# A change to a kernel

A Trainium2 kernel in raw Bass. Each change is traced through the code before it is run; then its result is given, and at the end why.

## The inputs

From the reference program:

~~~python
kernel_name = 'mk_lm_tower_d2_tok_ids512_r4_0eac89'
~~~

The reference program's inputs, by name, type and shape:

~~~text
x: int32 [8, 1024]
L0_tok_bin_embeddings: float32 [51, 128]
L0_tok_w1: float32 [1, 128]
L0_tok_b1: float32 [128]
L0_tok_w2: float32 [128, 128]
L0_tok_b2: float32 [128]
L0_attn_ln1_g: float32 [128]
L0_attn_ln1_b: float32 [128]
L0_attn_ln2_g: float32 [128]
L0_attn_ln2_b: float32 [128]
L0_attn_time_decay: float32 [128]
L0_attn_tm_q: float32 [1, 1, 128]
L0_attn_tm_k: float32 [1, 1, 128]
L0_attn_tm_v: float32 [1, 1, 128]
L0_attn_tm_g: float32 [1, 1, 128]
L0_attn_Wq: float32 [128, 128]
L0_attn_Wk: float32 [128, 128]
L0_attn_Wv: float32 [128, 128]
L0_attn_Wg: float32 [128, 128]
L0_attn_Wo: float32 [128, 128]
L0_attn_rms_scale: float32 [128]
L0_attn_W1: float32 [512, 128]
L0_attn_W2: float32 [128, 512]
L0_ffn_Wr: float32 [128, 8]
L0_ffn_W1: float32 [8, 128, 512]
L0_ffn_b1: float32 [8, 512]
L0_ffn_W2: float32 [8, 512, 128]
L0_ffn_b2: float32 [8, 128]
L1_attn_Lambda_re: float32 [128, 64]
L1_attn_Lambda_im: float32 [128, 64]
L1_attn_P: float32 [128, 64, 2]
L1_attn_B: float32 [128, 64, 2]
L1_attn_C: float32 [128, 64, 2]
L1_attn_D: float32 [128]
L1_attn_log_step: float32 [128]
L1_ffn_gate_w: float32 [4, 128]
L1_ffn_thr_w: float32 [1, 128]
L1_ffn_fc1_w: float32 [4, 128, 128]
L1_ffn_lora_A: float32 [4, 128, 16]
L1_ffn_lora_B: float32 [4, 16, 128]
L1_ffn_fc2_w: float32 [4, 128, 128]
~~~

## The kernel

This version passes the check below. Parts that the changes do not touch are left out, as marked.

~~~python
import numpy as np
import concourse.bass as bass
from concourse import mybir
from contextlib import ExitStack
F32 = mybir.dt.float32
I32 = mybir.dt.int32
U32 = mybir.dt.uint32
ALU = mybir.AluOpType
ACT = mybir.ActivationFunctionType
AX = mybir.AxisListType
P = 128
BATCH, SEQ, D = 8, 1024, 128
TILES = SEQ // P
NT = BATCH * TILES
TOK = BATCH * SEQ
HALF = 512
BINS = 51
class Steps:
    def __init__(self, eng, sem, i=0, per=0):
        self.eng, self.sem, self.base, self.per, self.n = eng, sem, i * per, per, 0
# ... lines 21 to 39 left out
    def sem(self, name):
        self.sems.append(self.nc.alloc_semaphore(f"{self.tag}_{name}"))
        return self.sems[-1]
# ... lines 43 to 63 left out
def guess_root(nc, act, dst, var, s_out, s_act, n):
    nc.scalar.activation(dst[:, :], var[:, :], ACT.Ln).then_inc(s_act, 1)
    act.wait_ge(s_act, n + 1)
    nc.scalar.activation(dst[:, :], dst[:, :], ACT.Exp, scale=-0.5).then_inc(s_out, 1)
# ... lines 68 to 81 left out
def row_stats(nc, k, stats, mean, rstd, tag):
    with ExitStack() as ctx:
        m = Mem(nc, ctx, tag, k["banks"])
        var, sq = m.sb("var", [P, NT]), m.sb("sq", [P, NT])
        s_dve, s_var, s_guess, s_act = m.sem("dve"), m.sem("var"), m.sem("guess"), m.sem("act")
        with nc.Block() as block:
            @block.vector
            def _(dve):
                st = Steps(dve, s_dve)
                merge_stats(nc, st, stats[:, :, :], mean[:, :], sq[:, :], var[:, :]).then_inc(s_var, 1)
                dve.wait_ge(s_guess, 1)
                refine_root(nc, st, rstd, var, sq)
            @block.scalar
            def _(act):
                nc.scalar.preload_act_table_set("natural_log_exp_and_others")
                act.wait_ge(s_var, 1)
                guess_root(nc, act, rstd, var, s_guess, s_act, 0)
# ... lines 99 to 161 left out
def embed_tokens(nc, w, k, H, stats):
    with ExitStack() as ctx:
# ... lines 164 to 186 left out
        s_in, s_f, s_w, s_wc = m.sem("in"), m.sem("float"), m.sem("weights"), m.sem("wcopied")
        s_tok = [m.sem(f"tok{c}") for c in range(4)]
        (s_relu, s_sim, s_sub, s_exp, s_prob, s_pT, s_pTc, s_emb, s_out) = (m.sem(n) for n in (
# ... lines 190 to 192 left out
        with nc.Block() as block:
            @block.sync
            def _(sp):
# ... lines 196 to 200 left out
                for c in range(4):
                    part = slice(TOK // 4 * c, TOK // 4 * c + TOK // 4)
                    sp.dma_start(tok[:, part], x[:, part].broadcast_to([P, TOK // 4])).then_inc(s_tok[c], 16)
            @block.tensor
            def _(pe):
# ... lines 206 to 225 left out
                def embed(g, u):
                    pe.wait_ge(s_pTc, g + 1)
                    after(pe, s_out, g - 1)
# ... lines 229 to 242 left out
            def _(act):
                def relu(g, u):
                    after(act, s_sim, g - 1)
                    nc.scalar.activation(hT[u][:, :], tok[:, bass.ds(g * HALF, HALF)], ACT.Relu, bias=k["b1"], scale=w1[:, 0:1]).then_inc(s_relu, 1)
                def exponent(g, u):
                    act.wait_ge(s_sub, g + 1)
                    nc.scalar.activation(prob[u][:, :, 1:BINS], ex[u][:, :, 1:BINS], ACT.Exp).then_inc(s_exp, 1)
# ... lines 250 to 252 left out
                def keep(g, u):
                    act.wait_ge(s_emb, g + 1)
                    nc.scalar.copy(H[:, bass.ds(g * 4, 4), :], pe_[u][:, :].rearrange("p (s d) -> p s d", s=4)).then_inc(s_out, 1)
# ... lines 256 to 273 left out
            def _(dve):
# ... lines 275 to 306 left out
                def take_stats(g):
                    dve.wait_ge(s_out, g + 1)
# ... lines 309 to 334 left out
NEAR = LEVELS[-1]
# ... lines 336 to 347 left out
def double_stats(nc, k, stats, mean, rstd, rstd2):
    with ExitStack() as ctx:
        m = Mem(nc, ctx, "dst", k["banks"])
        var, sq, var2 = (m.sb(n, [P, NT]) for n in ("var", "sq", "var2"))
        s_dve, s_var, s_out = m.sem("dve"), m.sem("var"), m.sem("guess")
        s_act = m.sem("act")
        TT, TS = nc.vector.tensor_tensor, nc.vector.tensor_scalar
        with nc.Block() as block:
            @block.vector
            def _(dve):
# ... lines 358 to 366 left out
                dve.wait_ge(s_out, 1)
# ... lines 368 to 371 left out
                dve.wait_ge(s_out, 2)
# ... lines 373 to 375 left out
            def _(act):
                for j, dst in enumerate((rstd, rstd2)):
                    act.wait_ge(s_var, j + 1)
                    guess_root(nc, act, dst, var2, s_out, s_act, j)
def attention(nc, w, k, H, X2, mean, rstd, stats):
    with ExitStack() as ctx:
# ... lines 382 to 405 left out
        up, down = m.sb("up", [P, P + 1]), m.sb("down", [P, P + 1])
# ... lines 407 to 415 left out
        S = {n: m.sem(n) for n in (
            "in lam ready shift xn res turned hs diff mix proj projc xvc ss ssv root rms rb qn exp "
            "v vT g vc01 vc23 vc4 kt u Zs rzb nearp nearc vsb vTsb gsb vcsb ktsb qk kend kc qc qin near1 near23 um state rz rg "
            "scoreA scoreB maskA maskB maskC av att wo x2 dveM dveO dveC dveF").split()}
# ... lines 420 to 426 left out
        with nc.Block() as block:
            @block.sync
            def _(sp):
                for dst, src in ((see, "c_see"), (heads, "c_heads"), (pick, "c_pick"), (up, "c_up"), (down, "c_down")):
# ... lines 431 to 464 left out
            def _(act):
                def new_tokens(b, first):
                    if not first:
                        act.wait_ge(S["turned"], 2 * b)
                    for t in range(TILES):
                        n = b * TILES + t
                        ins = nc.scalar.activation(xn[:, t, :], H[:, n, :], ACT.Identity, bias=shift2[:, bass.ds(n, 1)], scale=rstd2[:, bass.ds(n, 1)])
                    ins.then_inc(S["xn"], 1)
                def residual(b):
                    for t in range(TILES):
                        n = b * TILES + t
                        ins = nc.scalar.activation(X2[:, n, :], H[:, n, :], ACT.Identity, bias=shift[:, bass.ds(n, 1)], scale=rstd[:, bass.ds(n, 1)])
                    ins.then_inc(S["res"], 1)
                def keep_turned(b):
                    for j in range(2):
                        act.wait_ge(S["turned"], 2 * b + j + 1)
                        nc.scalar.activation(hs[:, 1 + HALF * j:1 + HALF * j + HALF], PS[:, 4 + j, :], ACT.Identity,
                                             bias=k["ln1_b"], scale=k["ln1_g"]).then_inc(S["hs"], 1)
# ... lines 483 to 496 left out
                def exponential(b, j):
                    a = (q, kk)[j]
                    act.wait_ge(S["qn"], 4 * b + 2 * j + 2)
                    nc.scalar.activation(a[:, :], a[:, :], ACT.Exp, scale=k["rms"]).then_inc(S["exp"], 1)
                def operands(b, first, last):
# ... lines 502 to 510 left out
                    nc.scalar.activation(rg[:, :], two_banks(0), ACT.Tanh, scale=0.5).then_inc(S["gsb"], 1)
# ... lines 512 to 542 left out
                nc.scalar.activation(lnl[:, 1:2], lnl[:, 0:1], ACT.Exp).then_inc(S["lam"], 1)
                act.wait_ge(S["lam"], 3)
                act.wait_ge(S["in"], 80)
                nc.scalar.activation(pw[:, :], up[:, :], ACT.Exp, scale=lnl[:, 0:1])
                nc.scalar.activation(rpw[:, :], down[:, :], ACT.Exp, scale=lnl[:, 0:1]).then_inc(S["lam"], 1)
# ... lines 548 to 565 left out
            def _(pe):
# ... lines 567 to 609 left out
                def operands(b, first, last):
# ... lines 611 to 616 left out
                    for name, b0, Wn, x_ in (("vT", 6, "Wv", 2), ("g", 0, "Wg", 3)):
                        if name == "vT":
                            pe.wait_ge(S["qn"], 4 * b + 4)
                        elif not first:
# ... lines 621 to 693 left out
                def core(b, first, last):
                    pe.wait_ge(S["kc"], b + 1)
                    pe.wait_ge(S["qc"], b + 1)
                    for k_ in range(KS):
                        if k_ % 2:
                            pe.wait_ge(S["maskC"], KS // 2 * b + k_ // 2 + 1)
                        for name, hs_ in (("A", (0, 1)), ("B", (2, 3))):
                            if k_ and k_ % 2 == 0:
                                pe.wait_ge(S["mask" + name], KS // 2 * b + k_ // 2)
                            elif k_ == 0 and name == "B":
                                pe.wait_ge(S["um"], b + 1)
                            elif k_ == 0 and not last:
# ... lines 706 to 746 left out
            def _(dve):
                TT, TS, STT = nc.vector.tensor_tensor, nc.vector.tensor_scalar, nc.vector.scalar_tensor_tensor
                def mixed(b, j):
                    STT(out=xm[j][:, :], in0=dk[:, :], scalar=(k["tm_q"], k["tm_k"], k["tm_v"], k["tm_g"])[j], in1=hs[:, 0:SEQ],
# ... lines 751 to 781 left out
                pair = lambda d: STT(out=blocks_out(d), in0=blocks(q[:, :])[:, :, d:NEAR], scalar=pw[:, d:d + 1],
# ... lines 783 to 786 left out
                def operands(b, first, last):
# ... lines 788 to 792 left out
                    pair(1).then_inc(S["near1"], 1)
# ... lines 794 to 796 left out
                    pair(2)
                    pair(3).then_inc(S["near23"], 1)
# ... lines 799 to 817 left out
                    for n in range(1, TILES - 1):
                        ins = STT(out=state[:, n + 1, :], in0=state[:, n, :], scalar=pw[:, P:P + 1], in1=state[:, n + 1, :], op0=ALU.mult, op1=ALU.add)
# ... lines 820 to 833 left out
                def gate(b):
                    dve.wait_ge(S["rzb"], b + 1)
                    dve.wait_ge(S["gsb"], b + 1)
                    STT(out=rg[:, :], in0=rg[:, :], scalar=1.0, in1=two_banks(6), op0=ALU.add, op1=ALU.mult).then_inc(S["rg"], 1)
# ... lines 838 to 868 left out
                STT(out=shift[:, :], in0=mean[:, :], scalar=-1.0, in1=rstd[:, :], op0=ALU.mult, op1=ALU.mult)
                STT(out=shift2[:, :], in0=mean[:, :], scalar=-1.0, in1=rstd2[:, :], op0=ALU.mult, op1=ALU.mult).then_inc(S["shift"], 1)
# ... lines 871 to 895 left out
EXPERTS, FF, CAP = 8, 512, 1024
NBLK = CAP // P
ROW = P + EXPERTS
def mlp(nc, w, k, H, X2, mean, rstd, stats, acc, load_next, next_loads):
    with ExitStack() as ctx:
# ... lines 901 to 907 left out
        s_xn, s_turned, s_h, s_up, s_gelu, s_down, s_out = (m.sem(n) for n in ("xn", "turned", "h", "up", "gelu", "down", "out"))
# ... lines 909 to 914 left out
        with nc.Block() as block:
            @block.sync
            def _(sp):
                load_next(sp, s_next)
                for g, u, first, last, lead in pairs(sp, G):
                    sp.wait_ge(s_out, g + 1)
# ... lines 921 to 925 left out
            def _(dve):
# ... lines 927 to 933 left out
                def add(g, u):
# ... lines 935 to 938 left out
                    nc.vector.tensor_tensor(H[:, c, :], H[:, c, :], po[u][:, :, :], ALU.add).then_inc(s_out, 1)
                    dve.wait_ge(s_out, g + 1)
# ... lines 941 to 951 left out
            def _(act):
                def keep_turned(g, u):
                    act.wait_ge(s_turned, g + 1)
                    nc.scalar.activation(hT[u][:, :], pt[:, :], ACT.Identity, bias=k["ln2_b"], scale=k["ln2_g"]).then_inc(s_h, 1)
# ... lines 956 to 963 left out
            def _(pe):
# ... lines 965 to 975 left out
                def down(g, u):
                    pe.wait_ge(s_gelu, 4 * g + 4)
                    after(pe, s_out, g - 1)
                    for t in range(4):
                        for f in range(4):
                            ins = nc.tensor.matmul(po[u][:, t, :], hid[u][:, f, P * t:P * t + P], k["W2T"][:, f, :],
                                                   start=(f == 0), stop=(f == 3), skip_group_check=True)
                    ins.then_inc(s_down, 1)
                turn(0, 0)
                for g, u, first, last, lead in pairs(pe, G):
# ... lines 986 to 988 left out
                    if not first:
                        down(g - 1, 1 - u)
                down(G - 1, 1)
def moe_tables():
    n = np.arange(P)
    same = (n[:, None] % EXPERTS == n[None, :] % EXPERTS).astype(np.float32)
    ahead = same * (n[:, None] // EXPERTS < n[None, :] // EXPERTS)
# ... lines 996 to 1002 left out
def route_buffers(m):
    return {"lists": m.sb("lists", [P, EXPERTS, NBLK], U32), "part16": m.sb("part16", [P, EXPERTS, NT], BF16),
            "blk16": m.sb("blk16", [P, EXPERTS, NT], BF16), "iota16": m.sb("iota16", [P, P, SPAN], BF16),
            "iota8": m.sb("iota8", [P, NBLK, NT], BF16), "ids16": m.sb("ids16", [P, NT], BF16), "ids": m.sb("ids", [P, 2 * NT]),
            "b1": m.sb("b1", [P, EXPERTS * 4])}
def moe_logits(nc, w, k, H, mean, rstd, rows, rt, ssm):
    with ExitStack() as ctx:
        m = Mem(nc, ctx, "rl", k["banks"])
        XN = 4
        Wr, iota = m.sb("Wr", [P, EXPERTS]), m.sb("iota", [P, P])
        Wsel = m.sb("Wsel", [P, 4, 4 * EXPERTS])
        b1r = m.sb("b1r", [EXPERTS * 4, P])
# ... lines 1015 to 1024 left out
        with nc.Block() as block:
# ... lines 1026 to 1037 left out
            def _(dve):
# ... lines 1039 to 1050 left out
                for j in range(4):
                    ins = nc.vector.tensor_copy(Wsel[:, j, EXPERTS * j:EXPERTS * j + EXPERTS], Wr[:, :])
# ... lines 1053 to 1058 left out
                nc.vector.tensor_copy(rt["b1"][:, :], pb1[:, 0:EXPERTS * 4])
# ... lines 1060 to 1070 left out
                nc.scalar.copy(rt["iota8"][:, :, :], spread(iota[:, 0:NBLK], NT))
                nc.scalar.copy(rt["ids16"][:, :], rt["ids"][:, 0:NT])
            @block.tensor
            def _(pe):
                def turn(g):
                    pe.wait_ge(s_xn, g + 1)
                    after(pe, s_xT, g - 1)
                    for t in range(4):
                        ins = nc.tensor.transpose(pt[g % 2][:, P * t:P * t + P], xn[g % XN][:, t, :], k["ident"][:, :])
                    ins.then_inc(s_turned, 1)
                def logits(g):
                    pe.wait_ge(s_xT, g + 1)
                    quadrant = slice(4 * EXPERTS * (g // 4), 4 * EXPERTS * (g // 4) + 4 * EXPERTS)
                    nc.tensor.matmul(pl[quadrant, :], Wsel[:, g % 4, :], xT[g % 2][:, :], start=(g % 4 == 0), stop=(g % 4 == 3)).then_inc(s_lg, 1)
                turn(0)
                pe.wait_ge(s_wsel, 2)
                pe.wait_ge(s_in, 64)
                nc.tensor.transpose(pb1[:, 0:EXPERTS * 4], b1r[:, :], k["ident"][0:EXPERTS * 4, 0:EXPERTS * 4]).then_inc(s_b1, 1)
                for g in range(GROUPS):
                    if g + 1 < GROUPS:
                        turn(g + 1)
                    logits(g)
                aside_pe(pe)
def moe_select(nc, w, k, rows, rt, ssm, HX, LM):
    with ExitStack() as ctx:
        m = Mem(nc, ctx, "rs", k["banks"])
# ... lines 1097 to 1102 stand in the diff
        mask, eq, scan = m.sb("mask", [P, HALF]), m.sb("eq", [P, HALF]), m.sb("scan", [P, HALF])
        posi, parti = m.sb("posi", [P, EXPERTS, NT], I32), m.sb("parti", [P, EXPERTS, NT], I32)
        blki = m.sb("blki", [P, EXPERTS, NT], I32)
        one = lambda n, dt=F32: m.sb(n, [P, 1], dt)
        mx, mxb, rsum, inv, cnt, clt, ceq, lim, off1 = (one(n) for n in "mx mxb rsum inv cnt clt ceq lim off1".split())
        mx8, mxr = m.sb("mx8", [1, EXPERTS]), m.sb("mxr", [1, P // EXPERTS, EXPERTS])
        cand, bit, take = one("cand", I32), one("bit", I32), one("take", I32)
        ROUNDS = 32
        bits = m.sb("bits", [P, ROUNDS + 2], I32)
        pl, pa, pt, pc = m.ps(), m.ps(), m.ps(), m.ps()
        ps = [m.ps((P, LQ, 64)) for u in range(4)]
        two = lambda n: [m.sem(f"{n}{u}") for u in range(2)]
# ... lines 1115 to 1121 stand in the diff
        TT, TS, STT = nc.vector.tensor_tensor, nc.vector.tensor_scalar, nc.vector.scalar_tensor_tensor
        ITERS = MODES // 4
        by_tile = lambda t: t.rearrange("p (c g e) -> p g c e", c=4, e=EXPERTS)
        with nc.Block() as block:
            @block.sync
            def _(sp):
                sp.dma_start(same[:, :], w["c_same"]).then_inc(s_in, 16)
                sp.dma_start(ahead[:, :], w["c_ahead"]).then_inc(s_in, 16)
                sp.wait_ge(s_prob, 1)
                sp.dma_start(rows_v[:, :, P:ROW], prob[:, :, :]).then_inc(s_in, 16)
                sp.wait_ge(s_in, 48)
            @block.tensor
            def _(pe):
                pe.wait_ge(s_dve, 1)
                nc.tensor.transpose(pa[0:1, 0:P], mx[:, :], k["ident"][:, :]).then_inc(s_pe, 1)
                pe.wait_ge(s_dve, 3)
                nc.tensor.matmul(pa[:, P:P + 4], mxr[:, :, :].rearrange("p a b -> p (a b)"), k["ones"][0:1, 0:4],
                                 start=True, stop=True).then_inc(s_pe, 1)
                pe.wait_ge(s_in, 32)
                pe.wait_ge(s_act, 1)
                nc.tensor.matmul(pa[:, 0:1], same[:, :], rsum[:, :], start=True, stop=True).then_inc(s_pe, 1)
                pe.wait_ge(s_dve, 7)
                for c in range(4):
# ... lines 1145 to 1151 stand in the diff
                                               start=True, stop=True, skip_group_check=True)
                    ins.then_inc(s_S[u], 1)
                def count(r):
                    pe.wait_ge(s_cnt, r + 1)
                    nc.tensor.matmul(pc[:, 0:1], same[:, :], cnt[:, :], start=True, stop=True).then_inc(s_mask, 1)
                for i in passes(pe, ITERS):
                    for v in range(2):
                        count(2 * i + v)
                        sums(i, 2 * v)
                        sums(i, 2 * v + 1)
                pe.wait_ge(s_dve2, 2)
                nc.tensor.matmul(pa[:, 0:1], same[:, :], clt[:, :], start=True, stop=False)
                nc.tensor.matmul(pa[:, 0:1], ahead[:, :], ceq[:, :], start=False, stop=True).then_inc(s_pe2, 1)
                pe.wait_ge(s_dve2, 7)
                nc.tensor.matmul(pa[:, 0:1], ahead[:, :], scan[:, HALF - 1:HALF], start=True, stop=True).then_inc(s_pe2, 1)
                pe.wait_ge(s_dve2, 9)
                for c in range(4):
                    ins = nc.tensor.transpose(pt[:, P * c:P * c + P], eq[:, P * c:P * c + P], k["ident"][:, :])
                ins.then_inc(s_pe2, 1)
            @block.scalar
            def _(act):
                nc.scalar.preload_act_table_set("natural_log_exp_and_others")
                act.wait_ge(s_dve, 5)
                nc.scalar.activation(expo[:, :], below[:, :], ACT.Exp, scale=-1.0, accum_out=rsum[:, :]).then_inc(s_act, 1)
                def keep_sums(i):
                    for u in (2, 3):
                        act.wait_ge(s_S[u], i + 1)
                        nc.scalar.copy(SS[:, :, i * 4 + u, :], ps[u][:, :, :]).then_inc(s_Sc[u], 1)
                for i in passes(act, ITERS):
                    first = isinstance(i, int)
# ... lines 1182 to 1201 stand in the diff
            @block.vector
            def _(dve):
                st = Steps(dve, s_dve)
                st.link(nc.vector.tensor_reduce(mx[:, :], pl[:, :], AX.X, ALU.max))
                for r in range(ROUNDS + 2):
                    nc.vector.memset(bits[:, r:r + 1], 1 << (ROUNDS - 1 - r) if 0 < r < ROUNDS else 0)
                nc.vector.memset(cand[:, :], 0)
                dve.wait_ge(s_pe, 1)
                st.link(nc.vector.tensor_reduce(mx8[:, :], pa[0:1, 0:P].rearrange("p (g e) -> p e g", e=EXPERTS), AX.X, ALU.max))
                st.link(nc.vector.tensor_copy(mxr[:, :, :], mx8[:, :].unsqueeze(1).broadcast_to([1, P // EXPERTS, EXPERTS])))
                dve.wait_ge(s_pe, 2)
                st.link(nc.vector.tensor_copy(mxb[:, :], pa[:, P:P + 1]))
                st.link(TS(below[:, :], pl[:, :], -1.0, mxb[:, 0:1], ALU.mult, ALU.add))
                def share():
                    dve.wait_ge(s_pe, 3)
                    st.link(nc.vector.reciprocal(inv[:, :], pa[:, 0:1]))
                    st.link(TS(expo[:, :], expo[:, :], inv[:, 0:1], None, ALU.mult))
                def test(r):
                    nc.vector.tensor_scalar(junk[:, :], below[:, :], cand[:, :].bitcast(F32), None, ALU.is_lt, ALU.add,
                                            accum_out=cnt[:, :]).then_inc(s_cnt, 1)
                    nc.vector.tensor_tensor(take[:, :], cand[:, :], bits[:, bass.ds(r + 1, 1)], ALU.bitwise_or)
                def decide(s2, r):
                    dve.wait_ge(s_mask, r + 1)
                    s2.link(STT(out=bit[:, :], in0=pc[:, 0:1], scalar=float(CAP), in1=bits[:, bass.ds(r, 1)], op0=ALU.is_ge, op1=ALU.mult))
                    s2.link(TT(cand[:, :], take[:, :], bit[:, :], ALU.bitwise_xor))
                share()
                for i in passes(dve, ITERS):
                    s5, s2 = Steps(dve, s_dve5, i, 2), Steps(dve, s_dve3, i, 4)
                    for v in range(2):
                        pair = (2 * v, 2 * v + 1)
                        r = 2 * i + v
                        test(r)
                        dve.wait_ge(s_guess[v], i + 1)
# ... lines 1235 to 1242 stand in the diff
                                nc.vector.tensor_copy(SS[:, :, i * 4 + u, :], ps[u][:, :, :]).then_inc(s_Sc[u], 1)
                        decide(s2, r)
                    s5.close()
                    s2.close()
                T = cand[:, :].bitcast(F32)
                s6 = Steps(dve, s_dve2)
                s6.link(TS(mask[:, :], below[:, :], T, None, ALU.is_lt, ALU.add, accum_out=clt[:, :]))
                s6.link(TS(eq[:, :], below[:, :], T, None, ALU.is_equal, ALU.add, accum_out=ceq[:, :]))
                s6.link(nc.vector.tensor_tensor_scan(scan[:, :], k["ones"][:, 0:1].broadcast_to([P, HALF]), eq[:, :], 0.0, ALU.mult, ALU.add))
                dve.wait_ge(s_pe2, 1)
                s6.link(TS(lim[:, :], pa[:, 0:1], -1.0, float(CAP), ALU.mult, ALU.add))
                s6.link(STT(out=eq[:, :], in0=scan[:, :], scalar=lim[:, 0:1], in1=eq[:, :], op0=ALU.is_le, op1=ALU.mult))
                s6.link(TT(mask[:, :], mask[:, :], eq[:, :], ALU.add))
                s6.link(nc.vector.tensor_tensor_scan(scan[:, :], k["ones"][:, 0:1].broadcast_to([P, HALF]), mask[:, :], 0.0, ALU.mult, ALU.add))
                TS(junk[:, :], mask[:, :], -65536.0, 65535.0, ALU.mult, ALU.add)
                dve.wait_ge(s_pe2, 2)
                s6.link(nc.vector.tensor_copy(off1[:, :], pa[:, 0:1]))
                s6.link(STT(out=eq[:, :], in0=scan[:, :], scalar=off1[:, 0:1], in1=junk[:, :], op0=ALU.add, op1=ALU.add))
                dve.wait_ge(s_pe2, 3)
                for e in range(EXPERTS):
                    ins = nc.vector.tensor_copy(posi[:, e, :].rearrange("p (g c) -> p g c", c=4), by_tile(pt[:, :])[:, :, :, e])
                s6.link(ins)
                TS(parti[:, :, :], posi[:, :, :], P - 1, None, ALU.bitwise_and)
                s6.link(TS(blki[:, :, :], posi[:, :, :], 7, None, ALU.logical_shift_right))
                nc.vector.tensor_copy(rt["part16"][:, :, :], parti[:, :, :])
# ... lines 1268 to 1275 left out
def moe_experts(nc, w, k, rows, acc, rt, y, s_scatter, ssm, HX, LM, fwds, Kt, odd, KA, KB, dc, H, stats, done, outer):
# ... lines 1277 to 1281 left out
    with ExitStack() as ctx:
        m = Mem(nc, ctx, "ex", k["banks"])
        two = lambda n: [m.sem(f"{n}{u}") for u in range(2)]
# ... lines 1285 to 1297 left out
        s_w, s_gather = two("w"), two("gather")
        s_turned, s_selT, s_up, s_gelu, s_down, s_out, s_wt, s_b2 = (m.sem(n) for n in (
            "turned", "selT", "up", "gelu", "down", "out", "wt", "b2"))
        s_oneb, s_rhs, s_onep, s_oused, s_half, s_list, s_blk = (m.sem(n) for n in ("oneb", "rhs", "onep", "oused", "half", "list", "blk"))
        W1_d, W2_d = w["L0_ffn_W1"], w["L0_ffn_W2"]
        combine = ssm_combine(nc, ssm, HX, LM, m, done["k"])
        folds = [hid[0][:, :, :].rearrange("p f (a x) -> p (f a) x", a=2)[:, j, :] for j in range(8)] + \
                [selT[0][:, 2 * P * j:2 * P * j + 2 * P] for j in range(2)]
        spectrum_pe, spectrum_act, spectrum_fold, spectrum_keep = ssm_spectrum(
            nc, ssm, Kt, odd, waves, fwds, KA, KB, dc, m, dict(zip(FOLDS, folds)), pt[0], pt[1], pf + [pid], done)
# ... lines 1308 to 1311 left out
        PARTS = (1, 1, 1, 2, 4, 4, 3, 0)
        AHEAD = 3
        with nc.Block() as block:
            @block.sync
            def _(sp):
                for e in range(EXPERTS):
# ... lines 1318 to 1324 left out
                for u in range(2):
                    sp.wait_ge(s_w[u], 48 * EXPERTS // 2)
                sp.wait_ge(s_oused, CH * EXPERTS)
                for s, n in enumerate(("kcos", "ksin")):
                    sp.dma_start(waves[:, s, :, :], w["c_" + n]).then_inc(done["waves"], 16)
                sp.wait_ge(done["k"], 2)
                sp.dma_start(fwds, w["c_fwd"]).then_inc(done["fwd"], 16)
                sp.wait_ge(s_scatter[1], ADDS * EXPERTS // 2)
# ... lines 1333 to 1337 left out
            def _(pool):
# ... lines 1339 to 1345 left out
                for e in range(EXPERTS):
                    if e + 2 < EXPERTS:
# ... lines 1348 to 1350 left out
                    pool.wait_ge(s_out, 2 * e + 2)
                    add_rows(nc, pool, e, acc, lists, y, s_scatter)
            @block.vector
            def _(dve):
                def places(e):
                    u = e % 2
                    after(dve, s_oused, CH * (e - 1))
                    nc.vector.tensor_tensor(rhs[u][:, NBLK:2 * NBLK, :], iota8[:, :, :], blk16[:, e, :].unsqueeze(1).broadcast_to([P, NBLK, NT]),
                                            ALU.is_equal).then_inc(s_oneb, 1)
                    for c in range(CH):
                        after(dve, s_oused, CH * (e - 1) + c + 1)
                        nc.vector.tensor_tensor(onep[c], iota16[:, :, :], part16[:, e, SPAN * c:SPAN * c + SPAN].unsqueeze(1).broadcast_to([P, P, SPAN]),
                                                ALU.is_equal).then_inc(s_onep, 1)
                        if c == 0:
                            dve.wait_ge(s_oneb, e + 1)
                            nc.vector.tensor_tensor(rhs[u][:, 0:NBLK, :], rhs[u][:, NBLK:2 * NBLK, :], ids16[:, :].unsqueeze(1).broadcast_to([P, NBLK, NT]),
                                                    ALU.mult).then_inc(s_blk, 1)
                            dve.wait_ge(s_blk, e + 1)
                            nc.vector.tensor_scalar(rhs[u][:, NBLK:2 * NBLK, :], rhs[u][:, NBLK:2 * NBLK, :], ids[:, NT:NT + 1], None, ALU.mult).then_inc(s_rhs, 1)
                def take_list(e):
                    dve.wait_ge(s_oused, CH * e + CH)
                    nc.vector.tensor_copy(half_id[:, :], pid[:, 0:2 * NBLK]).then_inc(s_half, 1)
                    dve.wait_ge(s_half, e + 1)
                    nc.vector.scalar_tensor_tensor(out=lists[:, e, :], in0=half_id[:, 0:NBLK], scalar=float(P), in1=half_id[:, NBLK:2 * NBLK],
                                                   op0=ALU.mult, op1=ALU.add).then_inc(s_list, 1)
                def weights(e):
                    dve.wait_ge(s_gather[e % 2], (e // 2 + 1) * ADDS)
                    nc.vector.tensor_copy(wt[e % 2][:, :], sel[e % 2][:, :, P + e]).then_inc(s_wt, 1)
                places(0)
                for u in range(2):
                    ins = nc.vector.memset(b2[u][:, :], 0.0)
                ins.then_inc(s_b2, 1)
                for e in range(AHEAD):
                    take_list(e)
                    places(e + 1)
                weights(0)
                part = 0
# ... lines 1388 to 1404 stand in the diff
                        dve.wait_ge(s_down, 2 * e + h + 1)
                        for t in range(4):
# ... lines 1407 to 1412 stand in the diff
                        nc.vector.bn_stats(stats[:, n, :], H[:, n, :])
                stk = spectrum_fold(dve)
                chunk_stats(0)
                chunk_stats(1)
                spectrum_keep(dve, stk)
                chunk_stats(2)
                chunk_stats(3)
            @block.scalar
            def _(act):
                def keep_turned(e):
                    for h in range(2):
                        act.wait_ge(s_turned, 2 * e + h + 1)
                        nc.scalar.copy(selT[h][:, :], pt[h][:, :]).then_inc(s_selT, 1)
                keep_turned(0)
                for e in range(EXPERTS):
                    for h in range(2):
                        for f in range(4):
                            j = 8 * e + 4 * h + f
                            act.wait_ge(s_up, j + 1)
                            nc.scalar.activation(hid[h][:, f, :], pf[j % 3][:, :], ACT.Gelu, bias=b1[:, 4 * e + f:4 * e + f + 1]).then_inc(s_gelu, 1)
                    if e + 1 < EXPERTS:
                        keep_turned(e + 1)
                nc.scalar.preload_act_table_set("natural_log_exp_and_others")
                spectrum_act(act)
            @block.tensor
            def _(pe):
# ... lines 1439 to 1452 left out
                        for t in range(4):
                            ins = nc.tensor.transpose(pt[h][:, P * t:P * t + P], sel[e % 2][:, 4 * h + t, 0:P], k["ident"][:, :])
                        ins.then_inc(s_turned, 1)
                def up(e):
                    u = e % 2
                    pe.wait_ge(s_w[u], 48 * (e // 2 + 1))
                    for h in range(2):
                        pe.wait_ge(s_selT, 2 * e + h + 1)
                        for f in range(4):
                            j = 8 * e + 4 * h + f
                            after(pe, s_gelu, j - 2)
                            nc.tensor.matmul(pf[j % 3][:, :], W1[u][:, P * f:P * f + P], selT[h][:, :], start=True, stop=True).then_inc(s_up, 1)
                def down(e):
                    u = e % 2
                    for h in range(2):
                        pe.wait_ge(s_gelu, 8 * e + 4 * h + 4)
                        after(pe, s_out, 2 * e + h - 1)
                        for t in range(4):
                            for f in range(4):
                                nc.tensor.matmul(po[h][:, t, :], hid[h][:, f, P * t:P * t + P], W2[u][:, f, :],
                                                 start=(f == 0), stop=False, skip_group_check=True)
                            ins = nc.tensor.matmul(po[h][:, t, :], k["row0"][:, :], b2[u][:, :], start=False, stop=True, skip_group_check=True)
                        ins.then_inc(s_down, 1)
                for e in range(AHEAD):
                    find(e)
# ... lines 1478 to 1488 stand in the diff
    return m.sb("raw", [P, 6, P]), m.sb("Ar", [P, FEXP, LORA])
FFN_LOADS = 16 * (FEXP + 4)
def load_ffn_inputs(sp, w, raw, Ar, s_in):
    for e in range(FEXP):
        sp.dma_start(raw[:, e, :], w["L1_ffn_fc2_w"][e]).then_inc(s_in, 16)
    sp.dma_start(raw[0:FEXP * LORA, 4, :], w["L1_ffn_lora_B"].rearrange("e r o -> (e r) o")).then_inc(s_in, 16)
    sp.dma_start(raw[0:FEXP, 5, :], w["L1_ffn_gate_w"]).then_inc(s_in, 16)
    sp.dma_start(raw[FEXP:FEXP + 1, 5, :], w["L1_ffn_thr_w"]).then_inc(s_in, 16)
    sp.dma_start(Ar[:, :, :], w["L1_ffn_lora_A"].rearrange("e h r -> h e r")).then_inc(s_in, 16)
def ffn(nc, w, k, H, mean, rstd, out, raw, Ar):
    with ExitStack() as ctx:
        m = Mem(nc, ctx, "ff", k["banks"])
        two = lambda n: [m.sem(f"{n}{u}") for u in range(2)]
        ER = FEXP * SLOT
        gw = m.sb("gw", [P, P])
        A, BT, fc2T = m.sb("A", [P, FEXP, SLOT]), m.sb("BT", [P, FEXP, SLOT]), m.sb("fc2T", [P, FEXP, P])
        M = m.sb("M", [ER, D])
        xn = [m.sb(f"xn{u}", [P, 4, P]) for u in range(2)]
        xT = [m.sb(f"xT{u}", [P, HALF]) for u in range(2)]
        hid = [m.sb(f"hid{u}", [P, FEXP, HALF]) for u in range(2)]
        lg = [m.sb(f"lg{u}", [P, 4, 8]) for u in range(2)]
        ex = [m.sb(f"ex{u}", [P, 4, FEXP]) for u in range(2)]
        sg = [m.sb(f"sg{u}", [P, 4]) for u in range(2)]
        t4 = [m.sb(f"t4{u}", [P, 4]) for u in range(2)]
        wide = [m.sb(f"wide{u}", [P, 4, ER]) for u in range(2)]
# ... lines 1514 to 1521 left out
        s_store = two("store")
# ... lines 1523 to 1548 left out
        with nc.Block() as block:
            @block.vector
            def _(dve):
# ... lines 1552 to 1565 left out
                def weigh(g, u):
                    st = Steps(dve, s_dve2, g, 8)
                    TT, TS = nc.vector.tensor_tensor, nc.vector.tensor_scalar
# ... lines 1569 to 1613 left out
            def _(act):
# ... lines 1615 to 1621 left out
                def exponent(g, u):
                    act.wait_ge(s_gatec, g + 1)
                    after(act, s_wide, g - 1)
                    nc.scalar.activation(ex[u][:, :, :], lg[u][:, :, 0:FEXP], ACT.Exp)
                    nc.scalar.activation(sg[u][:, :], lg[u][:, :, FEXP:FEXP + 1].rearrange("p a b -> p (a b)"), ACT.Tanh, scale=0.5).then_inc(s_exp, 1)
# ... lines 1627 to 1768 left out
def ssm_weights(nc, k, b, m, bank_a, bank_b):
# ... lines 1770 to 1777 left out
    TT, MUL = nc.vector.tensor_tensor, ALU.mult
# ... lines 1779 to 1793 left out
    def on_act(act):
        act.wait_ge(s_dve, 1)
        nc.scalar.activation(rsT[:, :], rsT[:, :], ACT.Exp).then_inc(s_act, 1)
    def on_dve_first(dve):
        st = Steps(dve, s_dve)
# ... lines 1799 to 1811 left out
        st.link(nc.vector.scalar_tensor_tensor(out=mi[:, :], in0=lr[:, :], scalar=2.0, in1=li[:, :], op0=MUL, op1=MUL))
# ... lines 1813 to 1843 left out
def ssm_combine(nc, b, HX, LM, m, s_k):
# ... lines 1845 to 1848 left out
    KP = [LM[:, u, :, :].rearrange("p (a b) (c d) -> p a b c d", a=2, c=4) for u in range(2)]
    tmp = [LM[:, 2 + j // 4, j % 4, :].rearrange("p (u a b) -> p u a b", u=2, a=2) for j in range(8)]
    TT, MUL = nc.vector.tensor_tensor, ALU.mult
    STT = nc.vector.scalar_tensor_tensor
# ... lines 1853 to 1863 left out
    def combine(dve, st, v, part):
        pair = [(u, 2 * v + u) for u in range(2)]
        if part == 0:
            for u, q in pair:
                sums = lambda kk: SS[:, q, :, :].rearrange("p n (a s) -> p (n a) s", a=2)[:, :, 8 * kk:8 * kk + 8]
                STT(out=A[u], in0=sums(0), scalar=T2(q), in1=sums(1), op0=MUL, op1=ALU.add)
                ins = STT(out=B[u], in0=sums(2), scalar=T2(q), in1=sums(3), op0=MUL, op1=ALU.add)
            st.link(ins)
        if part in (1, 2):
            u, q = pair[part - 1]
            pick = lambda X, c: X[u].rearrange("p h (v c) -> p v c h", c=2)[:, :, c, :]
            STT(out=KP[u][:, 0, 0], in0=pick(B, 1), scalar=NT_(q), in1=pick(A, 0), op0=MUL, op1=ALU.add)
            STT(out=KP[u][:, 0, 1], in0=pick(B, 0), scalar=T(q), in1=pick(A, 1), op0=MUL, op1=ALU.add)
            STT(out=KP[u][:, 1, 0], in0=pick(B, 1), scalar=T(q), in1=pick(A, 0), op0=MUL, op1=ALU.add)
            st.link(STT(out=KP[u][:, 1, 1], in0=pick(B, 0), scalar=NT_(q), in1=pick(A, 1), op0=MUL, op1=ALU.add))
        if part == 3:
# ... lines 1880 to 1886 left out
        if part == 4:
# ... lines 1888 to 1893 left out
        if part == 5:
# ... lines 1895 to 1897 left out
        if part == 6:
# ... lines 1899 to 1902 left out
        if part == 7:
# ... lines 1904 to 1911 left out
            for u, q in pair:
                out = lambda c: PQ[:, q, c, :].rearrange("p (a n) -> p a n", a=2)
                STT(out=out(0), in0=unpair(a0[:, u, 1, :]), scalar=NT_(q), in1=unpair(a0[:, u, 0, :]), op0=MUL, op1=ALU.add)
                ins = STT(out=out(1), in0=unpair(a0[:, u, 0, :]), scalar=T(q), in1=unpair(a0[:, u, 1, :]), op0=MUL, op1=ALU.add)
            ins.then_inc(s_k, 1)
            dve.wait_ge(s_k, v + 1)
    return combine
FOLDS = "s02 d02 s13 d13 f0 f4 r1 n1 r3 n3".split()
def split_rows(nc, Y, x, nb, st):
    TT, STT, MUL, ADD, SUB = nc.vector.tensor_tensor, nc.vector.scalar_tensor_tensor, ALU.mult, ALU.add, ALU.subtract
# ... lines 1922 to 1924 left out
    TT(y["s13"], x(1), x(3), ADD)
    st.link(TT(y["d13"], x(1), x(3), SUB))
    TT(y["f0"], y["s02"], y["s13"], ADD)
    TT(y["f4"], y["s02"], y["s13"], SUB)
    STT(out=y["r1"], in0=y["d13"], scalar=C8, in1=x(0), op0=MUL, op1=ADD)
    STT(out=y["r3"], in0=y["d13"], scalar=-C8, in1=x(0), op0=MUL, op1=ADD)
    STT(out=y["n1"], in0=y["s13"], scalar=C8, in1=x(2), op0=MUL, op1=ADD)
    return STT(out=y["n3"], in0=y["s13"], scalar=C8, in1=x(2), op0=MUL, op1=SUB)
def forward_parts(nc, at, fwd, Y, c, dst, nb):
    inputs = {0: ("f0", None), 1: ("f4", None), 2: ("r1", "n1"), 3: ("r1", "n1"), 4: ("d02", "d13"), 5: ("d02", "d13"),
              6: ("r3", "n3"), 7: ("r3", "n3")}
    a, b = inputs[c]
    terms = [(0, a), (1, b)] if b else [(0, a)]
    for part in range(2):
        n = 0
        for h in range(2):
            for j, name in terms:
                ins = nc.tensor.matmul(dst(part), fwd(at[c, h] + part + j), Y[name][:, h * nb * P:(h + 1) * nb * P],
                                       start=(n == 0), stop=(n == 2 * len(terms) - 1), skip_group_check=True)
                n += 1
    return ins
def ssm_spectrum(nc, b, Kt, odd, waves, fwds, KA, KB, dc, m, Y, pc, pd, pz, done):
    Drow, alt, PQ, p512 = (b[n] for n in ("Drow", "alt", "PQ", "p512"))
    at, NM = matrix_at()
    fwd = lambda n: fwds[:, n, :]
    spectrum_part = lambda c, part: pz[2 * part + c // 4][:, P * (c % 4):P * (c % 4) + P]
    s_pe, s_dve, s_kf, s_f, s_ka = (m.sem(n) for n in ("spe", "sdve", "kf", "f", "ka"))
    def on_pe(pe):
        pe.wait_ge(done["waves"], 32)
        for v in range(2):
            for t in range(4):
                c = slice(P * t, P * t + P)
                dst = (pc, pd)[v][:, c]
                for q in (2 * v, 2 * v + 1):
                    nc.tensor.matmul(dst, waves[:, 0, q, c], PQ[:, q, 0, :], start=(q == 2 * v), stop=False, skip_group_check=True)
                    ins = nc.tensor.matmul(dst, waves[:, 1, q, c], PQ[:, q, 1, :], start=False, stop=(q == 3), skip_group_check=True)
                if v == 0:
                    nc.tensor.matmul(dst, alt[:, :], p512[:, :], start=False, stop=True, skip_group_check=True)
        ins.then_inc(s_pe, 1)
        pe.wait_ge(done["fwd"], 16)
        pe.wait_ge(s_kf, 1)
        for c in range(NF):
            ins = forward_parts(nc, at, fwd, Y, c, lambda p_: spectrum_part(c, p_), 1)
        ins.then_inc(s_f, 1)
    def on_act(act):
        act.wait_ge(s_f, 1)
        for c in range(NF):
            for j in range(2 if c else 1):
                ins = nc.scalar.copy(KA[:, c, j, :], spectrum_part(c, 0))
        ins.then_inc(s_ka, 1)
    def fold(dve):
        st = Steps(dve, s_dve)
        st.link(nc.vector.memset(dc[:, :], 1.0))
        st.link(nc.vector.memset(dc[0:1, :], 0.0))
        dve.wait_ge(s_pe, 1)
        st.link(nc.vector.tensor_copy(odd, pd[:, :]))
        TT = nc.vector.tensor_tensor
        TT(Kt[:, 0:4, :].rearrange("p a b -> p (a b)"), pc[:, :], odd, ALU.add)
# ... lines 1983 to 1995 left out
def ssm_convolve(nc, w, k, H, X2, mean, rstd, KA, KB, stats, fwds, load_next, next_loads):
    with ExitStack() as ctx:
# ... lines 1998 to 2016 left out
        TT, MUL, ADD, SUB = nc.vector.tensor_tensor, ALU.mult, ALU.add, ALU.subtract
        STT = nc.vector.scalar_tensor_tensor
# ... lines 2019 to 2021 left out
        with nc.Block() as block:
# ... lines 2023 to 2029 left out
            def _(pe):
                def back(i):
                    pe.wait_ge(s_prod, NF * i + NF)
                    for j, (cs_, kind) in enumerate(results):
                        if j >= 4:
                            pe.wait_ge(s_zc, 8 * i + j - 3)
                        elif not isinstance(i, int):
# ... lines 2037 to 2045 left out
                def spectrum(i):
                    pe.wait_ge(s_y, i + 1)
                    for c in range(NF):
                        if c >= 4:
                            pe.wait_ge(s_used, NF * i + c - 3)
                        elif not isinstance(i, int):
# ... lines 2052 to 2077 left out
            def _(dve):
# ... lines 2079 to 2091 left out
                def products(i, c):
# ... lines 2093 to 2095 left out
                    elif not isinstance(i, int):
# ... lines 2097 to 2101 left out
                def outputs(i, part, s3):
# ... lines 2103 to 2105 left out
                    if part == 0:
# ... lines 2107 to 2109 left out
                    if part == 1:
# ... lines 2111 to 2113 left out
                    if part == 2:
# ... lines 2115 to 2119 left out
                    if part == 3:
# ... lines 2121 to 2124 left out
                    if part == 4:
# ... lines 2126 to 2129 left out
                    if part == 5:
                        STT(out=y2, in0=r3, scalar=C8, in1=y2, op0=MUL, op1=ADD)
                        s3.link(STT(out=y6, in0=i3, scalar=-C8, in1=y6, op0=MUL, op1=ADD))
                    if part in (6, 7):
                        for j in (0, 1) if part == 6 else (2, 3):
# ... lines 2135 to 2138 left out
                        if part == 7:
# ... lines 2140 to 2157 left out
def tower(nc, w, out):
# ... lines 2159 to 2161 left out
    with ExitStack() as ctx:
        m = Mem(nc, ctx, "all")
        k = constants(nc, m)
        HX = m.sb("HX", [P, 2 * NT, D])
# ... lines 2166 to 2173 left out
        LM = m.sb("LM", [P, 4, 4, HALF])
        flat = LM[:, :, :, :].rearrange("p a b c -> p (a b c)")
# ... lines 2176 to 2181 left out
        with ExitStack() as ctx2:
# ... lines 2183 to 2192 left out
            moe_select(nc, w, k, rows, rt, ssm, HX, LM)
            fin = Mem(nc, ctx2, "fin")
            done = {n: fin.sem(n) for n in ("k", "waves", "fwd")}
            moe_experts(nc, w, k, rows, acc, rt, y, s_scatter, ssm, HX, LM, fwds, Kt, odd, KA, KB, dc, H, stats, done, ctx2)
# ... lines 2197 to 2216 left out
~~~

## The check

Each version is built for the chip and then run in the instruction-level simulator with its race detector on. The run must end, and the outputs must be finite and agree with the reference within bounds. A version can fail by a data race, a semaphore race, a deadlock, NaN or inf, wrong values, a read of memory that it has not written, or a refusal by the build. The simulator fills memory that was never written with NaN and refuses most reads of bytes that still belong to an earlier tile.

## Change 1, to the kernel above

~~~diff
--- before.py
+++ after.py
@@ -1097,6 +1097,7 @@
         mr, q2, W2, tau2 = (ssm[n] for n in ("mr", "q2", "W2", "tau2"))
         SS = HX[:, :, :].rearrange("p a b -> p (a b)").rearrange("p (q i s) -> p q i s", q=LQ, i=64)
         sqr, guess, R = ([LM[:, j, u, :] for u in range(4)] for j in range(3))
+        sqr2, guess2, R2 = ([LM[:, j, 2 * v:2 * v + 2, :].rearrange("p u t -> p (u t)") for v in range(2)] for j in range(3))
         same, ahead = m.sb("same", [P, P]), m.sb("ahead", [P, P])
         below, expo, junk = m.sb("below", [P, HALF]), m.sb("expo", [P, HALF]), m.sb("junk", [P, HALF])
         prob = m.sb("prob", [P, NT, EXPERTS])
@@ -1115,7 +1116,7 @@
         s_in, s_pe, s_dve, s_act, s_probT, s_prob, s_dve2, s_pe2, s_pos = (m.sem(n) for n in (
             "in", "pe", "dve", "act", "probT", "prob", "dve2", "pe2", "pos"))
         s_cnt, s_mask, s_cand, s_dve3 = m.sem("cnt"), m.sem("mask"), m.sem("cand"), m.sem("dve3")
-        s_guess, s_R = two("guess"), [m.sem(f"R{u}") for u in range(4)]
+        s_guess, s_R = two("guess"), two("R")
         s_S, s_Sc = ([m.sem(f"{n}{u}") for u in range(4)] for n in ("S", "Sc"))
         s_act2, s_dve5 = m.sem("act2"), m.sem("dve5")
         rows_v = rows.rearrange("(n p) c -> p n c", p=P)
@@ -1145,7 +1146,7 @@
                     ins = nc.tensor.transpose(pt[:, P * c:P * c + P], expo[:, P * c:P * c + P], k["ident"][:, :])
                 ins.then_inc(s_probT, 1)
                 def sums(i, u):
-                    pe.wait_ge(s_R[u], i + 1)
+                    pe.wait_ge(s_R[u // 2], i + 1)
                     pe.wait_ge(s_Sc[u], i)
                     for q in range(LQ):
                         ins = nc.tensor.matmul(ps[u][:, q, :], R[u][:, P * q:P * q + P], W2[:, i * 4 + u, :, :].rearrange("p a b -> p (a b)"),
@@ -1182,20 +1183,18 @@
                     st = Steps(act, s_act2, i, 4)
                     for v in range(2):
                         pair = (2 * v, 2 * v + 1)
+                        act.wait_ge(s_R[v], i)
                         for u in pair:
-                            act.wait_ge(s_R[u], i)
                             ins = nc.scalar.activation(sqr[u], tau2[:, :], ACT.Square, bias=mr[:, bass.ds(i * 4 + u, 1)])
                         st.link(ins)
                         for u in pair:
                             ins = nc.scalar.activation(guess[u], sqr[u], ACT.Ln, bias=q2[:, bass.ds(i * 4 + u, 1)])
                         st.link(ins)
-                        for u in pair:
-                            ins = nc.scalar.activation(guess[u], guess[u], ACT.Exp, scale=-1.0)
-                        ins.then_inc(s_guess[v], 1)
+                        nc.scalar.activation(guess2[v], guess2[v], ACT.Exp, scale=-1.0).then_inc(s_guess[v], 1)
                         if v == 0 and first:
                             act.wait_ge(s_probT, 1)
                             nc.scalar.copy(prob[:, :, :].rearrange("p (g c) e -> p g c e", c=4), by_tile(pt[:, :])).then_inc(s_prob, 1)
-                        elif v == 0:
+                        elif v == 1 and not first:
                             keep_sums(i - 1)
                     st.close()
                 keep_sums(ITERS - 1)
@@ -1235,8 +1234,7 @@
                         for u in pair:
                             ins = STT(out=sqr[u], in0=sqr[u], scalar=q2[:, bass.ds(i * 4 + u, 1)], in1=guess[u], op0=ALU.add, op1=ALU.mult)
                         s5.link(ins)
-                        for u in pair:
-                            STT(out=R[u], in0=sqr[u], scalar=-2.0, in1=guess[u], op0=ALU.add, op1=ALU.mult).then_inc(s_R[u], 1)
+                        STT(out=R2[v], in0=sqr2[v], scalar=-2.0, in1=guess2[v], op0=ALU.add, op1=ALU.mult).then_inc(s_R[v], 1)
                         if v:
                             for u in (0, 1):
                                 dve.wait_ge(s_S[u], i + 1)
@@ -1388,17 +1386,6 @@
                 st = Steps(dve, m.sem("combine"))
                 for e in range(EXPERTS):
                     u = e % 2
-                    if e + AHEAD < EXPERTS:
-                        take_list(e + AHEAD)
-                    if e + AHEAD + 1 < EXPERTS:
-                        places(e + AHEAD + 1)
-                    for j in range(PARTS[e]):
-                        combine(dve, st, part // 8, part % 8)
-                        part += 1
-                    if e + 1 < EXPERTS:
-                        if e:
-                            dve.wait_ge(s_out, 2 * e)
-                        weights(e + 1)
                     dve.wait_ge(s_wt, e + 1)
                     after(dve, s_scatter[u], ADDS * (e // 2))
                     for h in range(2):
@@ -1407,6 +1394,17 @@
                             c = 4 * h + t
                             ins = nc.vector.tensor_scalar(y[u][:, c, :], po[h][:, t, :], wt[u][:, c:c + 1], None, ALU.mult)
                         ins.then_inc(s_out, 1)
+                    if e + AHEAD < EXPERTS:
+                        take_list(e + AHEAD)
+                    if e + AHEAD + 1 < EXPERTS:
+                        places(e + AHEAD + 1)
+                    if e + 1 < EXPERTS:
+                        if e:
+                            dve.wait_ge(s_out, 2 * e)
+                        weights(e + 1)
+                    for j in range(PARTS[e]):
+                        combine(dve, st, part // 8, part % 8)
+                        part += 1
                 def chunk_stats(c):
                     dve.wait_ge(s_H[c], 16)
                     for n in range(per * c, per * c + per):
@@ -1478,11 +1476,11 @@
                 turn(0)
                 for e in range(EXPERTS):
                     up(e)
+                    down(e)
                     if e + AHEAD < EXPERTS:
                         find(e + AHEAD)
                     if e + 1 < EXPERTS:
                         turn(e + 1)
-                    down(e)
                 spectrum_pe(pe)
 LORA, FEXP, SLOT = 16, 4, 32
 def ffn_inputs(m):
~~~

### Trace

1. The hunks, in order.
   - moe_select names: `sqr2, guess2, R2` are views of LM, two quarter rows each.
   - `s_R` shrinks from four semaphores to two.
   - PE `sums` waits on `s_R[u // 2]`.
   - ACT: one wait on `s_R[v]` per pair, one wide Exp, and `keep_sums(i - 1)` moves from v == 0 to v == 1.
   - DVE: one wide STT into `R2[v]`, with one increment.
   - moe_experts DVE: the `y` multiplication of block e moves ahead of `take_list`, `places`, `weights` and `combine`.
   - moe_experts PE: `down(e)` moves ahead of `find(e + AHEAD)` and `turn(e + 1)`.

2. Do the views name the same bytes? `R[u]` is `LM[:, 2, u, :]`. `R2[v]` is `LM[:, 2, 2 * v:2 * v + 2, :]` flattened, so R2[0] is R[0] and R[1] side by side, 1024 contiguous floats. The j = 0 and j = 1 views match `sqr` and `guess` likewise. The flattened dimensions are adjacent and partitions stay in dim 0. The operands are SBUF fp32 with the same function and scalars, legal on ACT and DVE. No space is added.

3. Are the wide reads preceded by all their writers? The Exp reads both halves of `guess2[v]`. Both Ln instructions precede it, and `st.link(ins)` sits on the second. The Trainium skill's PSUM page calls the ScalarE queue strict FIFO, so the link's step covers the first Ln too. The body of `link` is left out, but its placement is unchanged. On DVE, `s5.link(ins)` stands between the two `sqr` updates and the R2 STT. Counts per trip remain 4 links for `s_act2` and 2 for `s_dve5`, agreeing with the `per` values.

4. The semaphore values of `s_R`. DVE increments `s_R[v]` once per trip. At i = 0, ACT waits for 0, and PE `sums(0, 0)` and `sums(0, 1)` wait for `s_R[0]` at 1. At i = 1, ACT waits for 1 before Square overwrites `sqr[u]`; the increment comes from the STT that last read both `sqr2` and `guess2`. At the last trip PE waits for ITERS and gets exactly ITERS. A single increment by one instruction covers both halves, so neither half can be read early.

5. The moved `keep_sums`. Formerly ACT waited on `s_S[2]`, `s_S[3]` at i before raising `s_guess[1]` to i + 1. That chain kept DVE from overwriting R[2], R[3] while PE still read them. Now `s_guess[1]` rises first. Can R2[1] of trip i overwrite operands of `sums(i - 1, 2)` and `sums(i - 1, 3)`?
   - Before its v = 1 part, DVE runs `decide(s2, r)` with r = 2i, which does `dve.wait_ge(s_mask, r + 1)`.
   - The increment to 2i + 1 comes from the matmul of `count(2i)`.
   - PE order is `sums(i - 1, 2)`, `sums(i - 1, 3)`, then `count(2i)`.
   - For i = 1: `s_mask` at 3 means count(2) has completed, and it is issued after sums(0, 3).
   The Trainium skill's TensorE page says MATMULs start and complete in program order; only LDWEIGHTS is pulled ahead. A weight load that runs earlier reads earlier, which cannot hurt here. The wait on `s_mask` therefore replaces the lost chain.

6. R2[0] at trip i: DVE, in the v = 1 part of trip i − 1, does `dve.wait_ge(s_S[u], i + 1)` for u = 0 and 1, in that trip's own i. Both readers are finished.

7. Can the move lock? `sums(i, 2)` waits for `s_Sc[2]` at i, supplied by `keep_sums(i - 1)` in ACT trip i after the Exp. That keep waits for `s_S[2]` at i, from PE trip i − 1, which needed `s_Sc[2]` at i − 1, supplied in ACT trip i − 1. At i = 0 the need is zero and nothing is kept; at i = 1, keep_sums(0) supplies 1. The last keep follows the loop. The chain moves strictly backwards. PSUM bank ps[2] is rewritten only after `s_Sc[2]`, so no bank conflict appears.

8. Is `prob` still copied once? The `v == 0 and first` branch remains. With the new condition, the first trip skips keeping at v = 1 and later trips skip nothing else. This relies on only the peeled trip being an int, as that copy already does.

9. moe_experts PE, first trip: up(0), down(0), find(3), turn(1). down(0) needs `s_gelu` 4 and 8, from ACT after up(0). At h = 1 its `s_out` target is 0. DVE at e = 0 needs `s_wt` 1, from `weights(0)` in the preamble, and then `s_down` 1 and 2. Neither needs find(3) or turn(1). After y, `take_list(3)` waits for `s_oused` CH * 4, which find(3) supplies after down(0). places(3) was made in the preamble.

10. Middle trip e = 3. PE down(3) needs `s_out` 5 and 6, from y of e = 2. find(6) needs places(6), done in DVE trip 2. DVE trip 3 does y(3), then take_list(6) after find(6), places(7), and weights(4). weights(4) needs gather(4), which the Pool loop reaches in its trip 2; that needs list 4, taken in DVE trip 1, and Pool's earlier wait on `s_out` 4, from y(1). The inner waits of `find`, `turn` and the gather are in lines left out. The printed producers all lie in earlier positions, so no cycle closes.

11. Last trip: PE does up(7) and down(7); DVE does y(7), with no list, places or weights. PARTS[7] is 0, and the sixteen parts run in the same order through e = 6, so `done["k"]` still reaches 2.

12. Buffers under the new order. Does Gelu of e + 1 overwrite `hid` under down(e)? It waits for `s_up` from up(e + 1), still issued after down(e) on PE. Does `weights(e + 1)` overwrite `wt` in use? Its slot was last read by y(e − 1), and `dve.wait_ge(s_out, 2 * e)` still precedes it. `y[u]` keeps `after(dve, s_scatter[u], ADDS * (e // 2))`. `po[h]` is guarded by `s_out` at 2e + h − 1, exactly its last reader.

13. Tail reuse: `folds` lie in hid[0] and selT[0]. DVE has passed `s_down` 16 by then, after all up and down matmuls in PE order. For pt[0] and pt[1], up(7) waited for `s_selT`, so ACT has finished reading them before spectrum_pe writes.

14. Weighing. The riskiest access is the R2[1] write after the moved `keep_sums`; `dve.wait_ge(s_mask, r + 1)` in the v = 0 `decide` closes it through PE's in-order matmuls. The expert reordering keeps every producer ahead of its waiter. No fault is found in the printed lines, and the forecast is a pass, with residual doubt from the hidden waits.

Verdict before the run: it passes the check (chance of passing: 86 in 100).

### Result

The version failed with a data race.

~~~text
RaceCondition: Single-core race (core 0)
READ(moe_PQ) without proper synchronization with prior op WRITE(moe_PQ) which is DVE instruction #1541, but this READ is only synchronized with DVE instructions through #1525.
Prior Instruction I-5783 : DVE TensorScalarPtr wait:S[ex_combine]>=22 out=[dt.float32@moe_PQ_set+512:[[1024, 128], [1, 128]]] in=[dt.float32@all_LM_set+4224:[[8192, 128], [1, 2], [2, 64]], dt.float32@moe_tau_set+10:[[12, 128], [1, 1]], dt.float32@all_LM_set+4096:[[8192, 128], [1, 2], [2, 64]]] op0=AluOpType.mult reverse0=False op1=AluOpType.add reverse1=False apply_transpose=False is_tensor_scalar_addr=False is_scalar_tensor_tensor=True is_tensor_tensor_scan=False negate_second_output=False 
Current Instruction I-7251 :  PE Matmult out=[dt.float32@banks_set+512:[[4096, 128], [1, 128]]] in=[dt.float32@moe_PQ_set+512:[[1024, 128], [1, 128]], dt.float32@fin_scr_set+1024:[[4096, 128], [1, 128]]] start_tensor_calc=True stop_tensor_calc=False tile_size=(128, 128) tile_position=(0, 0) 
~~~

## Trying a fix

The message names a PE read of `moe_PQ` at offset 512, which is `PQ[:, 2, 0, :]`, the first matmul of v = 1 in `on_pe`. The write is DVE #1541, the STT into `out(0)` for q = 2 in part 7 of `combine`; PE is ordered only through DVE #1525. `PARTS` places combine parts 13 to 15 in trip 6. Formerly they preceded y(6), so `down(7)`, whose h = 1 half waits for `s_out` 14, also covered them. The change puts `combine` after y(6), so that count no longer covers them. `done["waves"]` does not wait for them, and `done["fwd"]`, which does, is awaited after these matmuls. PE needs the count that part 7 raises, `done["k"]` at 2. A wait at the head of `on_pe` keeps the new DVE order; SP already waits before loading `fwds`.

~~~diff
--- before.py
+++ after.py
@@ -1950,4 +1950,5 @@
     def on_pe(pe):
         pe.wait_ge(done["waves"], 32)
+        pe.wait_ge(done["k"], 2)
         for v in range(2):
             for t in range(4):
~~~

`s_k` is `done["k"]`; its second increment sits on the last STT of v = 1, after every write to `PQ`, so all reads in `on_pe` are ordered. DVE reaches it in trip 6, needing only `down(6)` and earlier PE work, so no cycle closes. No count or space changes. The remaining risk is another lost ordering in left-out lines after the spectrum; the expert loop itself ran ahead of this read. Chance of passing: 89 in 100.

The patched version passed the check.

The run confirms that the wait closes the reported read and that no other fault appears; the patched version was not run on a chip. It cures the fault and keeps every hunk. What it gives up is that the v = 0 matmuls also wait for the v = 1 parts. The forecast's "needing only `down(6)` and earlier PE work" is false: before those parts DVE also waits for `s_scatter[0]` and, in `weights(7)`, for `s_gather[1]`.

## Why change 1 failed

The rule comes from the Trainium skill's overview: engines run in parallel and meet only through semaphores, so a read on PE needs a wait, direct or through a chain over other engines, that is satisfied only after the DVE write.

Before the change the last PQ writes were ordered only because they stood ahead of y(6): PE's `after(pe, s_out, 2 * e + h - 1)` was written to guard `po[h]`. On a chip nothing would order the read either, so stale PQ is possible; how often is not run.

The trace in hindsight. Step 11 stops short: "the sixteen parts run in the same order through e = 6, so `done["k"]` still reaches 2." The count is right, but the step never asked who waits for that 2 before reading PQ. The only printed waiter outside `combine` is SP, ahead of the `c_fwd` load.

Step 13 examined the tail's reuse of `hid[0]`, `selT[0]` and the `pt` banks, and skipped the tail's new input, PQ. Step 12 treated `s_out` at 2e + h − 1 only as the guard of `po[h]`, and missed what else it ordered.

Step 14 went wrong: it called the R2[1] write the riskiest access and found no fault in the printed lines, though the PQ write in `combine` and its read in `on_pe` without a wait on `done["k"]` are both printed.

Step 5, which closes the moved `keep_sums` through `s_mask`, holds: the patched version keeps those edits and passes.

To carry over. When work is moved behind an instruction that raises a semaphore, list everything that semaphore's waiters on other engines read or overwrite later, and check that some wait or chain of waits still orders the moved accesses before those.
